# A change to a kernel

A Trainium2 kernel in raw Bass. Each change is traced through the code before it is run; then its result is given, and at the end why.

## The inputs

From the reference program:

~~~python
kernel_name = 'mk_conv_seq_d2_conv_nchw256_r4_4a30dc'
~~~

The reference program's inputs, by name, type and shape:

~~~text
x: float32 [8, 64, 32, 32]
L0_conv_ln1_scale: float32 [64]
L0_conv_ln1_bias: float32 [64]
L0_conv_w_qkv: float32 [64, 192]
L0_conv_b_qkv: float32 [192]
L0_conv_w_proj: float32 [64, 64]
L0_conv_b_proj: float32 [64]
L0_conv_rel_bias_table: float32 [225, 8]
L0_conv_ln2_scale: float32 [64]
L0_conv_ln2_bias: float32 [64]
L0_conv_w_mlp1: float32 [64, 256]
L0_conv_b_mlp1: float32 [256]
L0_conv_w_mlp2: float32 [256, 64]
L0_conv_b_mlp2: float32 [64]
L1_conv_pw1_w: float32 [64, 64]
L1_conv_pw1_b: float32 [64]
L1_conv_fc1_w: float32 [128, 64]
L1_conv_fc1_b: float32 [128]
L1_conv_fc2_w: float32 [64, 128]
L1_conv_fc2_b: float32 [64]
L1_conv_off_w: float32 [6, 64]
L1_conv_off_b: float32 [6]
L1_conv_dw3: float32 [64, 1, 3, 3]
L1_conv_dw5: float32 [64, 1, 5, 5]
L1_conv_dw7: float32 [64, 1, 7, 7]
L1_conv_pw_w: float32 [64, 192]
L1_conv_pw_b: float32 [64]
~~~

## The kernel

This version passes the check below. Parts that the changes do not touch are left out, as marked.

~~~python
import numpy as np
import concourse.bass as bass
from concourse import mybir
from contextlib import ExitStack
B, C, H, W = 8, 64, 32, 32
WS, NH, HD = 8, 8, 8
NB4 = B // 2
PIX = H * W
COLS = NB4 * PIX
G = 512
NG = COLS // G
NW = G // (WS * WS)
T = WS * WS
# ... lines 14 to 16 left out
TAP = 7
PAD = TAP // 2
PATCH = WS * (2 * WS - 1)
PW = W + 2 * PAD
PIMG = PW * (H + 2 * PAD)
SHIFTS = 128 // KS
# ... lines 23 to 29 stand in the diff
_bh, _c = _p // C, _p % C
def _valid():
    v = np.zeros((128, len(KERNELS), NKT), np.float32)
    for i, k in enumerate(KERNELS):
        o = (TAP - k) // 2
        for shift in range(SHIFTS):
            for t in range(NKT):
# ... lines 37 to 58 left out
_WEIGHTS = {"vec": 16, "proj_w": 128, "mlp2_w": 2 * C, "pw1_w": 128, "fc1_w": 2 * C, "fc2_w": C, "off_w": 6,
            "off_bias": 6, "fc2_bias": C, "fuse_w": 3 * C, "taps": 3 * NTAP}
_RAW = {"qkv": 3 * 128, "proj": 128, "mlp1": HIDDEN}
# ... lines 62 to 72 left out
def conv_seq_kernel(nc, d, out):
# ... lines 74 to 76 left out
    with ctx:
        attention_memory = ExitStack()
        def sb(name, shape, dt=F32, stack=ctx):
            return stack.enter_context(nc.sbuf_tensor(name, shape, dt))
        def sem(name):
            return ctx.enter_context(nc.semaphore(name))
        consts = sb("consts", [128, NCONST])
        center_average = sb("center_average", [128, 2, 128], F32R)
# ... lines 85 to 87 left out
        x = sb("x", [128, COLS])
        x1 = x2 = x
        weights = sb("weights", [128, NWEIGHT])
# ... lines 91 to 93 left out
        vec = weight("vec")
# ... lines 95 to 100 left out
        qkv_w = sb("qkv_w", [128, 3, 128])
        mlp1_w = sb("mlp1_w", [128, 2, HIDDEN], F32R)
        qkv_bias = sb("qkv_bias", [128, 3])
        q_bias = sb("q_bias", [128, 1])
        proj_bias = sb("proj_bias", [128, 1])
        mlp1_bias = sb("mlp1_bias", [128, 2])
        eps = sb("eps", [128, 1])
        square_logvar = sb("square_logvar", [128, 2, G])
# ... lines 109 to 115 stand in the diff
        r_sum = sb("r_sum", [128, NG])
        gaps = sb("gaps", [128, 2, B])
        def at(name, shape, dt=F32):
            return sb(name, shape, dt, attention_memory)
# ... lines 120 to 142 left out
        images = sb("images", [128, 2, NB4, PIMG], F32R)
        shifted = sb("shifted", [128, 2, 2, SIMG], F32R)
        conv_w0 = sb("conv_w0", [128, 2, NKT, 128], F32R)
# ... lines 146 to 157 stand in the diff
            n, a0, out = 2 * nb, 0, {}
            for name, shape in (("off_products", (n, 6)), ("greater", (n, C)), ("equal", (n, C)), ("diag", (n, C)),
                                ("score_rep", (SHIFTS, KS)), ("live", (3, n, NTAP)), ("score_row", (C,)), ("offset", (n, 6)),
# ... lines 161 to 163 left out
                out[name] = space[:, a0:a0 + size].rearrange(f"p ({dims}) -> p {dims}", **dict(zip("abc", shape)))
                a0 += size
            return out
# ... lines 167 to 173 stand in the diff
            "x_high", "ac_x1", "po_pick", "x_low", "square_low", "x1_low", "square2_low", "dv_whole2", "dv_high2",
# ... lines 175 to 181 stand in the diff
        HIDDEN0, MLP, PW1, GATE, CONV0 = 3, 1, (7, 2), 0, 3
        def x_view(g, s):
            base = g * G + s * (G // 2)
# ... lines 185 to 187 left out
        def image_rows(part, n, b4, half):
            img = images[:, part, bass.ds(b4, 1), :].rearrange("p b (y x) -> p (b y) x", x=PW)
            return img[:, PAD + half * 16:PAD + half * 16 + 16, PAD:PAD + W]
# ... lines 191 to 193 left out
        def factors(b4, bh, m):
            o = (TAP - KERNELS[m]) // 2
            shape = [128, NKT // TAP, KERNELS[m], C]
# ... lines 197 to 199 left out
        def odd_row_weights(copy, bh, part, shifts):
            w = conv_w[bh][:, part].bitcast(F32)
            for shift in shifts:
                if shift > 0:
                    ins = copy(conv_w[bh][shift * KS:(shift + 1) * KS, part, :, C:], w[(shift - 1) * KS:shift * KS, :, 0:C])
                else:
                    ins = copy(conv_w[bh][0:KS, part, TAP:, C:], w[128 - KS:, 0:TAP, 0:C])
            return ins
        GATE_STEPS, GATE_PE, GATE_ACT = 19, 3, 4
        MAX_BANKS = (MAX0, MAX0 + 1, MISC1)
# ... lines 210 to 217 left out
        def low_of_x1(engine, c):
            engine.wait_ge(S["ac_x1"], c + 1)
            low_part(engine, x1[:, bass.ds(c * G, G)], parts[:, 0, :], parts[:, 1, :]).then_inc(S["x1_low"], 1)
        def low_of_square2(engine, c):
            engine.wait_ge(S["ac_sq2"], c + 1)
            low_part(engine, square2, parts[:, 0, :], parts[:, 1, :]).then_inc(S["square2_low"], 1)
        def low_of_square(engine):
# ... lines 225 to 231 stand in the diff
            def load_x(b4, columns, done):
                for bh in range(2):
                    sp.dma_start(x[bh * C:(bh + 1) * C, b4 * PIX + columns.start:b4 * PIX + columns.stop],
                                 d["x"][bh * NB4 + b4, :, columns]).then_inc(done, 16)
            load_x(0, slice(0, G), S["x_first"])
            sp.dma_start(consts[:, NFIRST:], d["consts"][:, NFIRST:]).then_inc(S["consts_in"], 16)
            side = 2 * WS - 1
            run = ((WS - 1) * side + WS) * NH
            for n, name in enumerate(("rel_flipped", "rel_table")):
                src = bass.AP(d[name].tensor, d[name].offset, [[side * NH, WS], [NH, WS], [1, run]])
                sp.dma_start(rel_raw[:, n, :, :].rearrange("p f h -> p (f h)")[:, 0:run], src).then_inc(S["rel_in"], 16)
            nqkv = _RAT["qkv"][1]
            sp.dma_start(raw[:, nqkv:], d["raw"][:, nqkv:]).then_inc(S["raw_in"], 16)
# ... lines 245 to 248 left out
            def spread_keys(n):
                sp.wait_ge(S["ac_k_high"], n + 1)
                if n == 0:
                    sp.wait_ge(S["k_heads_zeroed"], 1)
                else:
                    sp.wait_ge(S["pe_max"], NW * n)
                for h in range(NH):
                    sp.dma_start(of_head(k_heads, h)[:, h, :].bitcast(F32).rearrange("p (s c) -> p s c", s=2),
                                 of_head(k_parts, h)[:, n % 2, :, 0, :].bitcast(F32)).then_inc(S["k_heads_in"], 16)
            def spread_parts(n, half):
                if n == 0:
                    sp.wait_ge(S["zeroed"], ZERO_Q_HEADS)
                else:
                    sp.wait_ge(S["pe_scores"], NW * (n - 1) + (half + 1) * NW // 2)
                sp.wait_ge(S["dv_k_low"], n + 1)
                for bh in range(2):
                    r = slice(bh * C, (bh + 1) * C)
                    sp.dma_start(k_blocks[r, half, :, :, bh * T:(bh + 1) * T].bitcast(F32).rearrange("p l w t -> p (l w) t"),
                                 k_parts[r, n % 2, half, :, :].bitcast(F32).rearrange("p l (w t) -> p (l w) t", t=T)
                                 ).then_inc(S[f"k_blocks_in{half}"], 16)
                sp.wait_ge(S["dv_q_low"], n + 1)
                some = slice(half * G // 2, (half + 1) * G // 2)
                for h in range(NH):
                    sp.dma_start(of_head(q_heads, h)[:, :, h, some].bitcast(F32), of_head(q_parts, h)[:, n % 2, half, :, :].bitcast(F32)
                                 ).then_inc(S[f"q_heads_in{half}"], 16)
# ... lines 274 to 277 left out
            for b4 in range(2, NB4):
                load_x(b4, slice(0, PIX), S[f"x_in{b4}"])
            for g in range(NG - 1):
                for half in range(2):
                    spread_parts(g + 1, half)
# ... lines 283 to 289 stand in the diff
            def store(b4, bh):
                sp.wait_ge(S["dv_result"], 2 * b4 + bh + 1)
                sp.dma_start(out[bass.ds(bh * NB4 + b4, 1), :, :].rearrange("b c f -> (b c) f"),
# ... lines 293 to 295 left out
            with sp.Fori(0, NB4 - 1) as i:
                for bh in range(2):
                    sp.wait_ge(S["pe_conv"], 2 * i + bh + 1)
                    copy_images(i + 1, bh)
                    store(i, bh)
            for bh in range(2):
                store(NB4 - 1, bh)
            sp.wait_ge(S["out_done"], 16 * B)
        @block.gpsimd
        def _(pool):
# ... lines 306 to 317 left out
            def step(g, far, after, prev):
                if far is not None:
                    low_of_next_square(far)
                if prev is not None:
                    low_of_x1(pool, prev)
                    low_of_square2(pool, prev)
# ... lines 324 to 331 left out
            with pool.Fori(1, NG // 2 - 2) as i:
                step(2 * i, 2 * i + 2, 2 * i + 3, 2 * i - 1)
                step(2 * i + 1, 2 * i + 3, 2 * i + 4, 2 * i)
            step(NG - 4, NG - 2, NG - 1, NG - 5)
            step(NG - 3, NG - 1, None, NG - 4)
# ... lines 337 to 346 stand in the diff
                pool.wait_ge(S["ac_relu"], n + 1)
                pool.tensor_tensor(image_rows(1, n, b4, half), relu_out[:, half, :].rearrange("p (y x) -> p y x", x=W),
# ... lines 349 to 363 stand in the diff
            act.dma_start(consts[:, 0:NFIRST], d["consts"][:, 0:NFIRST]).then_inc(S["center_in"], 16)
            act.dma_start(vec, d["weights"][:, 0:_WAT["vec"][1]]).then_inc(S["qkv_in"], 16)
            nqkv = _RAT["qkv"][1]
# ... lines 367 to 383 left out
            def inverse_deviation(n):
                act.wait_ge(S["pe_var"], n + 1)
                act.activation(logvar, psum[:, MISC0, :], ACT.Ln, bias=eps[:, 0:1]).then_inc(S["ac_log"], 1)
                act.wait_ge(S["ac_log"], n + 1)
                act.activation(rstd[:], logvar, ACT.Exp, scale=-0.5).then_inc(S["ac_rstd"], 1)
            def evacuate_k(n, par):
                act.wait_ge(S["pe_k"], n + 1)
                if not (isinstance(n, int) and n < 2):
# ... lines 392 to 394 left out
                act.activation(k_parts[:, par, :, 0, :], halves(psum[:, MISC1, :]), ACT.Identity, bias=qkv_bias[:, 1:2]).then_inc(S["ac_k_high"], 1)
            def evacuate_q(n, par):
                act.wait_ge(S["pe_q"], n + 1)
                if not (isinstance(n, int) and n < 2):
                    act.wait_ge(S["q_heads_in0"], 16 * NH * (n - 1))
                    act.wait_ge(S["q_heads_in1"], 16 * NH * (n - 1))
                act.activation(q_parts[:, par, :, 0, :], halves(psum[:, MISC0, :]), ACT.Identity, bias=q_bias[:, 0:1]).then_inc(S["ac_q_high"], 1)
                act.wait_ge(S["ac_q_high"], n + 1)
                if not (isinstance(n, int) and n == 0):
                    act.wait_ge(S["pe_max"], NW * n)
                else:
                    act.wait_ge(S["zeroed"], ZERO_Q_BLOCKS)
                for bh in range(2):
                    r = slice(bh * C, (bh + 1) * C)
                    ins = act.copy(q_blocks[r, :, bh * T:(bh + 1) * T].rearrange("p (s w) t -> p s w t", s=2),
                                   q_parts[r, par, :, 0, :].bitcast(F32).rearrange("p s (w t) -> p s w t", t=T))
# ... lines 411 to 422 left out
            def evacuate_projection(c):
                act.wait_ge(S["pe_proj"], c + 1)
                act.activation(projected[:], psum[:, MISC1, :], ACT.Identity, bias=proj_bias[:, 0:1]).then_inc(S["ac_proj"], 1)
# ... lines 426 to 432 left out
            def inverse_deviation2(c):
                act.wait_ge(S["pe_var2"], c + 1)
                act.activation(logvar2, psum[:, VAR2_LAST if isinstance(c, int) and c == NG - 1 else MISC0, :], ACT.Ln, bias=eps[:, 0:1]).then_inc(S["ac_log2"], 1)
                act.wait_ge(S["ac_log2"], c + 1)
# ... lines 437 to 439 left out
            def step(g, nxt, far, after, prev, par):
# ... lines 441 to 462 left out
                if far is not None:
                    evacuate_k(far, par)
                    evacuate_q(far, par)
# ... lines 466 to 468 left out
            act.dma_start(weights[:, _WAT["vec"][1]:], d["weights"][:, _WAT["vec"][1]:]).then_inc(S["weights_in"], 16)
# ... lines 470 to 489 left out
            with act.Fori(1, NG // 2 - 2) as i:
# ... lines 491 to 496 left out
            def gelu(n, par, blocks=range(4)):
                for m in blocks:
# ... lines 499 to 510 stand in the diff
                               bias=vec[:, 9:10]).then_inc(S["ac_relu"], 1)
            def gate(k):
                mem, n = gates[k], 2 * GATES[k][1]
# ... lines 514 to 521 left out
            def high_weights(u, bh):
                act.wait_ge(S["dv_whole"], u + 1)
                if not (isinstance(u, int) and u < 2):
                    act.wait_ge(S["pe_conv"], u - 1)
                act.copy(conv_w[bh][:, 0, :, 0:C], whole_w[:, bh]).then_inc(S["ac_high"], 1)
                act.wait_ge(S["ac_high"], u + 1)
                odd_row_weights(act.copy, bh, 0, range(SHIFTS))
                act.wait_ge(S["low_weights"], u + 1)
                odd_row_weights(act.copy, bh, 1, range(2)).then_inc(S["ac_odd"], 1)
            gelu(0, 0)
            act.wait_ge(S["pe_pv"], 2 * NG)
            gelu(1, 1, range(0, 2))
# ... lines 534 to 562 stand in the diff
                for bh in range(2):
                    high_weights(2 * b4 + bh, bh)
        @block.tensor
        def _(pe):
            def over_channels(bank, which):
                for part in range(2):
                    ins = pe.matmul(psum[:, bank, :], center_average[:, which, :], parts[:, part, :], start=part == 0, stop=part == 1)
                return ins
            def centered(n):
                pe.wait_ge(S["x_low"], n + 1)
                if not (isinstance(n, int) and n == 0):
                    pe.wait_ge(S["dv_normed"], n)
                if not (isinstance(n, int) and n < 4):
                    pe.wait_ge(S["dv_whole2"], n - 3)
                over_channels(NORM, 0).then_inc(S["pe_xc"], 1)
            def variance(n):
                pe.wait_ge(S["square_low"], n + 1)
                if not (isinstance(n, int) and n == 0):
                    pe.wait_ge(S["dv_q_low"], n)
                over_channels(MISC0, 1).then_inc(S["pe_var"], 1)
            def keys(n):
                pe.wait_ge(S["dv_normed"], n + 1)
                if not (isinstance(n, int) and n == 0):
                    pe.wait_ge(S["dv_max"], NW * (n - 1) + 6)
                pe.matmul(psum[:, MISC1, :], qkv_w[:, 1, :], normed[:], start=True, stop=True).then_inc(S["pe_k"], 1)
            def queries(n):
                if not (isinstance(n, int) and n < 3):
                    pe.wait_ge(S["ac_log2"], n - 2)
# ... lines 591 to 596 left out
            def scores_for_max(n, w):
# ... lines 598 to 602 left out
                elif w == 2:
                    pe.wait_ge(S["dv_k_low"], n + 1)
                    if not (isinstance(n, int) and n < 2):
                        pe.wait_ge(S["ac_proj"], n - 1)
# ... lines 607 to 613 left out
            def scores(g, w):
                if w == 0:
                    pe.wait_ge(S["dv_minus"], g + 1)
                if not (isinstance(g, int) and NW * g + w < 2):
                    pe.wait_ge(S["ac_probs"], NW * g + w - 1)
                if w % (NW // 2) == 0:
                    half = w // (NW // 2)
                    pe.wait_ge(S[f"k_blocks_in{half}"], 32 * (g + 1))
                    pe.wait_ge(S[f"q_heads_in{half}"], 16 * NH * (g + 1))
# ... lines 623 to 628 left out
            def weighted_values(g, quad, par):
                pe.wait_ge(S["ac_v"], 4 * (g + 1))
                pe.wait_ge(S["ac_probs"], NW * g + 4 * quad + 4)
                if not (isinstance(g, int) and g == 0 and quad == 0):
                    pe.wait_ge(S["dv_att"], 2 * g + quad)
                for p in range(4):
                    for hh in range(2):
                        for j in range(4):
                            w, head = 4 * quad + p, 4 * hh + j
                            at = (w * NH + head) * 32 - 16 * hh
                            pe.matmul(psum[32 * j:32 * j + 32, PV, p * T:(p + 1) * T], v_blocks[:, par, at:at + 32],
# ... lines 640 to 648 left out
            def projection(c):
                pe.wait_ge(S["dv_att"], 2 * (c + 1))
                pe.wait_ge(S["dv_k_low"], c + 3 if not isinstance(c, int) or c + 3 < NG else NG)
                pe.matmul(psum[:, MISC1, :], proj_w, attended[:], start=True, stop=True).then_inc(S["pe_proj"], 1)
            def centered2(c):
                pe.wait_ge(S["x1_low"], c + 1)
                if not isinstance(c, int) or c + 3 < NG:
                    pe.wait_ge(S["dv_normed"], c + 4)
                else:
                    pe.wait_ge(S["dv_whole2"], c)
                over_channels(NORM, 0).then_inc(S["pe_xc2"], 1)
            def variance2(c):
# ... lines 661 to 667 stand in the diff
                    pe.wait_ge(S["ac_log2"], c)
                else:
                    pe.wait_ge(S["ac_log"], c + 4)
                over_channels(bank, 1).then_inc(S["pe_var2"], 1)
            def step(g, nxt, far, prev, par):
# ... lines 673 to 689 left out
                weighted_values(g, 0, par)
# ... lines 691 to 708 left out
                weighted_values(g, 1, par)
# ... lines 710 to 713 left out
            for m in range(3):
                ins = pe.matmul(psum[:, PV, m:m + 1], qkv_raw[:, m, :], vec[:, 1:2], start=True, stop=True)
# ... lines 716 to 719 left out
            for f in range(2):
                pe.matmul(psum[:, PV, 3 + f:4 + f], mlp1_raw[0:C, f * 128:(f + 1) * 128], vec[0:C, 3:4], start=True, stop=True)
# ... lines 722 to 739 left out
            with pe.Fori(1, NG // 2 - 2) as i:
# ... lines 741 to 744 left out
            step(NG - 2, NG - 1, None, NG - 3, 0)
            step(NG - 1, None, None, NG - 2, 1)
            def mlp1(n, blocks=range(4)):
# ... lines 748 to 762 stand in the diff
                            pe.wait_ge(S["ac_gelu"], 4 * n + 2 * bh + 2)
                        ins = pe.matmul(psum[bh * C:(bh + 1) * C, MLP, :], mlp2_w[:, f, :], hidden[:, par, 2 * bh + f, :],
                                        start=f == 0, stop=f == 1)
                ins.then_inc(S["pe_mlp2"], 1)
            def pointwise1(n, half):
                pe.wait_ge(S["dv_x2"], n + 1)
                pe.matmul(psum[:, PW1[half], :], pw1_w, x2[:, bass.ds(n * G, G)], start=True, stop=True).then_inc(S["pe_pw1"], 1)
            def gate_means(k):
                mem, n = gates[k], 2 * GATES[k][1]
                pe.wait_ge(S["gate_dve"], k * GATE_STEPS + 3)
                pe.matmul(psum[:, GATE, 8:8 + 6 * n], ones, mem["off_products"].rearrange("p b t -> p (b t)"), start=True, stop=True)
                pe.matmul(psum[:, GATE, 0:n], fc1_w, gaps[:, 0, 2 * GATES[k][0]:2 * GATES[k][0] + n], start=True,
                          stop=True).then_inc(S["gate_pe"], 1)
            def gate_scores(k):
                mem, n = gates[k], 2 * GATES[k][1]
                pe.wait_ge(S["gate_dve"], k * GATE_STEPS + 4)
                pe.matmul(psum[0:n, GATE, 64:64 + C], mem["fc1_out"], fc2_w, start=True, stop=True).then_inc(S["gate_pe"], 1)
            def gate_spread(k):
                mem, n = gates[k], 2 * GATES[k][1]
# ... lines 782 to 784 left out
                pe.matmul(psum[:, GATE, 0:n], mem["score_rep"][0:n], consts[0:n, a:a + n], start=True, stop=True).then_inc(S["gate_pe"], 1)
            mlp1(0)
            mlp1(1, range(0, 2))
# ... lines 788 to 815 stand in the diff
                    pe.wait_ge(S["po_no_row"], 2)
                    pe.wait_ge(S["ac_odd"], u + 1)
                    pe.wait_ge(S["dv_odd"], u + 1)
                    pe.wait_ge(S[f"shift_in{bh}"], 16 * SHIFTS * (b4 + 1))
                    if not (isinstance(b4, int) and b4 == 0):
                        pe.wait_ge(S["dv_result"], u - 1)
                for t in tiles:
                    y, x0 = t // TAP * SHIFTS, t % TAP
                    for w_part, part in ((0, 0), (0, 1), (1, 0)):
                        img = shifted[:, bh, part, :].rearrange("p (y x) -> p y x", x=PW)
                        ins = pe.matmul(psum[:, CONV0 + bh, :], conv_w[bh][:, w_part, t, :], img[:, y:y + H - 1:2, x0:x0 + W],
# ... lines 827 to 839 stand in the diff
        @block.vector
        def _(dve):
            dve.memset(eps[:], EPS1).then_inc(S["eps_set"], 1)
# ... lines 843 to 852 left out
            dve.tensor_scalar(qkv_w[:, 0, :], qkv_raw[:, 0, :], vec[:, 0:1], SCALE, ALU.mult, ALU.mult)
            dve.tensor_scalar(qkv_w[:, 1:3, :], qkv_raw[:, 1:3, :], vec[:, 0:1], None, ALU.mult)
            dve.wait_ge(S["pe_qkv_bias"], 1)
            dve.tensor_tensor(qkv_bias[:], psum[:, PV, 0:3], vec[:, 4:7], ALU.add).then_inc(S["dv_qkv_bias"], 1)
            dve.wait_ge(S["dv_qkv_bias"], 1)
            dve.tensor_scalar(q_bias[:], qkv_bias[:, 0:1], SCALE, None, ALU.mult).then_inc(S["qkv_ready"], 1)
            def other_weights():
                dve.wait_ge(S["raw_in"], 16)
                dve.wait_ge(S["pe_biases"], 1)
                dve.tensor_scalar(mlp1_raw, mlp1_raw, vec[:, 2:3], None, ALU.mult).then_inc(S["dv_scaled"], 1)
# ... lines 863 to 866 left out
                dve.tensor_tensor(mlp1_bias[:], psum[:, PV, 3:5], vec[:, 11:13], ALU.add)
                dve.tensor_tensor(proj_bias[:], psum[:, PV, 5:6], vec[:, 7:8], ALU.add).then_inc(S["weights_ready"], 1)
# ... lines 869 to 886 left out
            def k_low(n, par):
                dve.wait_ge(S["ac_k_high"], n + 1)
                dve.scalar_tensor_tensor(k_parts[:, par, :, 1, :], halves(psum[:, MISC1, :]), qkv_bias[:, 1:2],
                                         k_parts[:, par, :, 0, :].bitcast(F32), ALU.add, ALU.subtract).then_inc(S["dv_k_low"], 1)
            def q_low(n, par):
                dve.wait_ge(S["ac_q_high"], n + 1)
                dve.scalar_tensor_tensor(q_parts[:, par, :, 1, :], halves(psum[:, MISC0, :]), q_bias[:, 0:1],
                                         q_parts[:, par, :, 0, :].bitcast(F32), ALU.add, ALU.subtract).then_inc(S["dv_q_low"], 1)
# ... lines 895 to 911 left out
            def add_residual(c):
                dve.wait_ge(S["ac_proj"], c + 1)
                for s in range(2):
                    ins = dve.tensor_tensor(x_view(c, s), stripe(projected, s), x_view(c, s), ALU.add)
                ins.then_inc(S["dv_x1"], 1)
# ... lines 917 to 926 stand in the diff
                    r = slice(bh * C, (bh + 1) * C)
                    ins = dve.tensor_copy(normed2[r, bh, bass.ds(c * G, G)], rstd2[r, :])
                ins.then_inc(S["dv_high2"], 1)
            def low_of_normed2(c, bh):
                dve.wait_ge(S["dv_high2"], c + 1)
                r, other = slice(bh * C, (bh + 1) * C), slice((1 - bh) * C, (2 - bh) * C)
                low_part(dve, rstd2[r, :], normed2[r, bh, bass.ds(c * G, G)], normed2[other, bh, bass.ds(c * G, G)]
                         ).then_inc(S["dv_normed2"], 1)
            def step(g, nxt, far, prev, older, par):
                if older is not None:
                    high_of_normed2(older)
                    for bh in range(2):
                        low_of_normed2(older, bh)
                if prev is not None:
                    add_residual(prev)
# ... lines 942 to 951 left out
                if prev is not None:
                    normalise2(prev)
                if far is not None:
                    k_low(far, par)
                    q_low(far, par)
# ... lines 957 to 973 left out
            with dve.Fori(1, NG // 2 - 2) as i:
                step(2 * i, 2 * i + 1, 2 * i + 2, 2 * i - 1, 2 * i - 2, 0)
                step(2 * i + 1, 2 * i + 2, 2 * i + 3, 2 * i, 2 * i - 1, 1)
            step(NG - 4, NG - 3, NG - 2, NG - 5, NG - 6, 0)
# ... lines 978 to 994 stand in the diff
                dve.tensor_reduce(r_sum[:, bass.ds(n, 1)], relu_out[:, half, :], AX.X, ALU.add).then_inc(S["dv_rsum"], 1)
            def step_done(k, n):
                dve.wait_ge(S["gate_dve"], k * GATE_STEPS + n)
            def gate_means(k):
                mem, (b0, nb) = gates[k], GATES[k]
                dve.wait_ge(S["zeroed"], NZERO)
                dve.wait_ge(S["dv_hsum"], 2 * (b0 + nb))
                dve.wait_ge(S["dv_rsum"], 2 * (b0 + nb))
                for i, sums in enumerate((h_sum, r_sum)):
                    ins = dve.tensor_reduce(mem["pooled"][:, i, :], sums[:, 2 * b0:2 * (b0 + nb)].rearrange("p (b s) -> p b s", s=2),
                                            AX.X, ALU.add)
                ins.then_inc(S["gate_dve"], 1)
                step_done(k, 1)
                for bh in range(2):
                    r = slice(bh * C, (bh + 1) * C)
                    at = slice(2 * b0 + bh, 2 * (b0 + nb), 2)
                    dve.tensor_scalar(gaps[r, 1, at], mem["pooled"][r, 1, :], 1.0 / PIX, None, ALU.mult)
                    ins = dve.tensor_scalar(gaps[r, 0, at], mem["pooled"][r, 0, :], 1.0 / PIX, vec[r, 9:10], ALU.mult, ALU.add)
                ins.then_inc(S["gate_dve"], 1)
                step_done(k, 2)
                full = [128, 2 * nb, 6]
                dve.tensor_tensor(mem["off_products"], gaps[:, 1, 2 * b0:2 * (b0 + nb)].unsqueeze(2).to_broadcast(full),
                                  off_w.unsqueeze(1).to_broadcast(full), ALU.mult).then_inc(S["gate_dve"], 1)
            def gate_hidden(k):
                mem, n = gates[k], 2 * GATES[k][1]
                dve.wait_ge(S["gate_pe"], k * GATE_PE + 1)
                dve.tensor_scalar(mem["fc1_out"], psum[:, GATE, 0:n], vec[:, 13:14], 0.0, ALU.add, ALU.max).then_inc(S["gate_dve"], 1)
            def gate_scores(k):
                mem, n = gates[k], 2 * GATES[k][1]
                row = mem["score_row"][0:n]
                dve.wait_ge(S["gate_pe"], k * GATE_PE + 2)
                dve.tensor_tensor(row, psum[0:n, GATE, 64:64 + C], fc2_bias[0:n], ALU.add).then_inc(S["gate_dve"], 1)
                dve.tensor_tensor(mem["offset"], psum[:, GATE, 8:8 + 6 * n].rearrange("p (b t) -> p b t", t=6),
                                  off_bias.unsqueeze(1).to_broadcast([128, n, 6]), ALU.add).then_inc(S["gate_dve"], 1)
            def gate_spread(k):
                mem, n = gates[k], 2 * GATES[k][1]
# ... lines 1031 to 1036 left out
            def gate_mask(k):
                mem, n = gates[k], 2 * GATES[k][1]
                greater, equal = mem["greater"], mem["equal"]
                dve.wait_ge(S["gate_pe"], k * GATE_PE + 3)
                dve.tensor_copy(mem["score_col"], psum[:, GATE, 0:n]).then_inc(S["gate_dve"], 1)
                step_done(k, 9)
                col = mem["score_col"].unsqueeze(2).to_broadcast([128, n, C])
                every = psum[:, GATE, 128:128 + n * C].rearrange("p (b c) -> p b c", c=C)
                dve.tensor_tensor(equal, every, col, ALU.is_equal).then_inc(S["gate_dve"], 1)
                dve.tensor_tensor(greater, every, col, ALU.is_gt)
                step_done(k, 10)
                dve.tensor_tensor(equal, equal, const("earlier").unsqueeze(1).to_broadcast([128, n, C]), ALU.mult).then_inc(S["gate_dve"], 1)
                step_done(k, 11)
                dve.tensor_tensor(greater, greater, equal, ALU.add).then_inc(S["gate_dve"], 1)
                step_done(k, 12)
                dve.tensor_reduce(mem["rank"], greater, AX.X, ALU.add).then_inc(S["gate_dve"], 1)
                step_done(k, 13)
                dve.tensor_scalar(mem["rank"], mem["rank"], float(KS), None, ALU.is_lt).then_inc(S["gate_dve"], 1)
            def gate_taps(k):
                mem, n = gates[k], 2 * GATES[k][1]
                mine = tap_w[:, :, 2 * GATES[k][0]:2 * GATES[k][0] + n, :]
                dve.wait_ge(S["gate_act"], k * GATE_ACT + 4)
                dve.tensor_scalar(mem["gain"], mem["gain"], 1.0, None, ALU.add).then_inc(S["gate_dve"], 1)
                step_done(k, 15)
                full = [128, 3, n, NTAP]
                by_kernel = lambda v, i: v.rearrange("p b (m two) -> p m b two", two=2)[:, :, :, i:i + 1].to_broadcast(full)
                dve.tensor_tensor(mine, taps.unsqueeze(2).to_broadcast(full), by_kernel(mem["gain"], 0), ALU.mult
                                  ).then_inc(S["gate_dve"], 1)
                dve.tensor_tensor(mem["live"], const("valid").rearrange("p (m t) -> p m t", t=NTAP).unsqueeze(2).to_broadcast(full),
                                  mem["rank"].unsqueeze(1).unsqueeze(3).to_broadcast(full), ALU.mult).then_inc(S["gate_dve"], 1)
                step_done(k, 16)
                dve.tensor_tensor(mine, mine, by_kernel(mem["shift"], 1), ALU.add).then_inc(S["gate_dve"], 1)
                step_done(k, 18)
                dve.tensor_tensor(mine, mine, mem["live"], ALU.mult).then_inc(S["gate_dve"], 1)
                step_done(k, 19)
            def whole_weights(b4, bh):
                u = 2 * b4 + bh
                dve.tensor_tensor(taps_window(whole_w[:, bh], 2), *factors(b4, bh, 2), ALU.mult)
                dve.tensor_tensor(product5[:], *factors(b4, bh, 1), ALU.mult)
                dve.tensor_tensor(product3[:], *factors(b4, bh, 0), ALU.mult).then_inc(S["dv_product"], 1)
                dve.wait_ge(S["dv_product"], 2 * u + 1)
                window = taps_window(whole_w[:, bh], 1)
                dve.tensor_tensor(window, window, product5[:], ALU.add).then_inc(S["dv_product"], 1)
                dve.wait_ge(S["dv_product"], 2 * u + 2)
                window = taps_window(whole_w[:, bh], 0)
                dve.tensor_tensor(window, window, product3[:], ALU.add).then_inc(S["dv_whole"], 1)
            def low_weights(b4, bh):
                dve.wait_ge(S["ac_high"], 2 * b4 + bh + 1)
                low_part(dve, whole_w[:, bh], conv_w[bh][:, 0, :, 0:C], conv_w[bh][:, 1, :, 0:C]).then_inc(S["low_weights"], 1)
                dve.wait_ge(S["low_weights"], 2 * b4 + bh + 1)
                odd_row_weights(dve.tensor_copy, bh, 1, range(2, SHIFTS)).then_inc(S["dv_odd"], 1)
            def result(b4, bh):
                dve.wait_ge(S["pe_conv"], 2 * b4 + bh + 1)
                r = slice(bh * C, (bh + 1) * C)
                image = x2[r, bass.ds(b4 * PIX, PIX)].rearrange("p (y two x) -> p y two x", two=2, x=W)
                for parity in range(2):
                    rows = image[:, :, parity, :]
# ... lines 1094 to 1126 stand in the diff
            gate_mask(1)
            gate_taps(1)
            whole_weights(1, 1)
            result(0, 1)
            low_weights(1, 1)
            for b4 in range(2, NB4):
                for bh in range(2):
                    whole_weights(b4, bh)
                    result(b4 - 1, bh)
                    low_weights(b4, bh)
            result(NB4 - 1, 0)
            result(NB4 - 1, 1)
# ... lines 1139 to 1146 left out
def _layout(inputs):
# ... lines 1148 to 1150 left out
    for k in KERNELS:
        o = (TAP - k) // 2
        w = np.pad(a[f"{L1}dw{k}"][:KS, 0], ((0, 0), (o, o + 1), (o, o)))
        kernels.append(w.reshape(KS, NKT // TAP, SHIFTS, TAP).transpose(2, 0, 1, 3).reshape(128, NTAP))
# ... lines 1155 to 1164 left out
    vec = [(r, 0, by_channel) for r in halves] + [(0, 11, a[L0 + "b_mlp1"].reshape(2, 128).T), (0, 13, a[L1 + "fc1_b"].reshape(128, 1))]
    table = a[L0 + "rel_bias_table"]
    return {
        "x": a["x"].reshape(B, C, PIX),
        "consts": _constants(),
        "weights": _pack(_WEIGHTS, {
            "vec": vec,
# ... lines 1172 to 1202 left out
~~~

## The check

Each version is built for the chip and then run in the instruction-level simulator with its race detector on. The run must end, and the outputs must be finite and agree with the reference within bounds. A version can fail by a data race, a semaphore race, a deadlock, NaN or inf, wrong values, a read of memory that it has not written, or a refusal by the build. The simulator fills memory that was never written with NaN and refuses most reads of bytes that still belong to an earlier tile.

## Change 1, to the kernel above

~~~diff
--- before.py
+++ after.py
@@ -23,7 +23,7 @@
 NKT = (TAP + 1) // SHIFTS * TAP
 SIMG = PW * (PIMG // PW - (SHIFTS - 1))
 NTAP = NKT
-GATES = ((0, NB4 // 2), (NB4 // 2, NB4 // 2))
+GATES = ((0, 1), (1, NB4 - 1))
 EPS1 = 1e-5
 SCALE = float(HD) ** -0.5
 _p = np.arange(128)
@@ -109,7 +109,7 @@
         square, logvar = square_logvar[:, 0, :], square_logvar[:, 1, :]
         square_logvar2 = sb("square_logvar2", [128, 2, G])
         square2, logvar2 = square_logvar2[:, 0, :], square_logvar2[:, 1, :]
-        mlp_out, relu_out = square_logvar, square_logvar2
+        relu_out = square_logvar
         maxima = sb("maxima", [128, NW * NH])
         maxima_t = sb("maxima_t", [128, T])
         h_sum = sb("h_sum", [128, NG])
@@ -146,12 +146,13 @@
         before_v = 2 * NH * G + 4 * G + NH * G + 2 * G + NW * 128 + 3 * NH * T + 128 + NW * NH * T
         small = sb("small", [128, before_v - 2 * NB4 * PIMG - 4 * SIMG - 2 * NKT * 128])
         hidden = sb("hidden", [128, 2, 4, G])
-        gate0_memory, gate1_memory = sb("gate0_memory", [128, 1600]), sb("gate1_memory", [128, 1600])
+        gate0_memory = sb("gate0_memory", [128, 1024])
+        product5 = sb("product5", [128, 2, 5, C])
+        product3 = sb("product3", [128, 2, 3, C])
+        gate1_memory = sb("gate1_memory", [128, 2048])
+        whole_w = sb("whole_w", [128, 2, NKT, C])
         conv_w1 = sb("conv_w1", [128, 2, NKT, 128], F32R)
         conv_w = (conv_w0, conv_w1)
-        whole_w = sb("whole_w", [128, 2, NKT, C])
-        product5 = sb("product5", [128, 2, 5, C])
-        product3 = sb("product3", [128, 2, 3, C])
         tap_w = small[:, 0:3 * B * NTAP].rearrange("p (m b t) -> p m b t", m=3, b=B)
         ones = small[:, 3 * B * NTAP:3 * B * NTAP + 128]
         def gate_memory(space, nb):
@@ -167,7 +168,7 @@
         gates = (gate_memory(gate0_memory[:], GATES[0][1]), gate_memory(gate1_memory[:], GATES[1][1]))
         psum = ctx.enter_context(nc.psum_tensor("psum", [128, 8, 512], F32))
         NORM, MISC0, MISC1, MAX0, PROB0, PV = 0, 1, 2, 3, 5, 7
-        VAR2_LAST = MISC1
+        VAR2_LAST = 6
         S = {n: sem(n) for n in (
             "zeroed", "k_heads_zeroed", "v_zeroed", "eps_set", "center_in", "consts_in", "x_first", "x_in0", "x_in1", "x_in2", "x_in3", "qkv_in", "raw_in", "weights_in", "rel_in",
             "pe_qkv_bias", "dv_qkv_bias", "qkv_ready", "pe_biases", "weights_ready", "dv_rel_high", "rel_ready", "dv_center", "dv_scaled", "dv_high",
@@ -175,7 +176,7 @@
             "pe_xc", "pe_var", "pe_q", "pe_k", "pe_v", "pe_max", "pe_maxt", "pe_scores", "pe_pv", "pe_proj", "pe_xc2", "pe_var2",
             "ac_sq", "ac_log", "ac_rstd", "ac_q_high", "ac_k_high", "ac_v", "ac_probs", "ac_proj", "ac_sq2", "ac_log2", "ac_rstd2",
             "dv_normed", "dv_k_low", "dv_q_low", "k_heads_in", "q_blocked", "k_blocks_in0", "k_blocks_in1", "q_heads_in0", "q_heads_in1", "dv_max", "dv_maxt", "dv_minus", "dv_inv", "dv_att", "dv_x1", "dv_normed2",
-            "pe_mlp1", "pe_mlp2", "pe_pw1", "ac_gelu", "ac_mlp", "ac_relu", "dv_x2", "dv_hsum", "dv_rsum",
+            "pe_mlp1", "pe_mlp2", "pe_pw1", "ac_gelu", "ac_relu", "dv_x2", "dv_hsum", "dv_rsum",
             "po_images",
             "gate_dve", "gate_pe", "gate_act", "dv_product", "dv_whole", "po_no_row", "ac_high", "ac_odd", "low_weights", "dv_odd",
             "shift_in0", "shift_in1", "pe_conv", "dv_result", "out_done")}
@@ -225,7 +226,7 @@
             low_part(engine, square, parts[:, 0, :], parts[:, 1, :]).then_inc(S["square_low"], 1)
         def halves(t):
             return t.rearrange("p (s c) -> p s c", s=2)
-        ZERO_Q_BLOCKS, ZERO_Q_HEADS, NZERO = 1, 4, 5
+        ZERO_Q_BLOCKS, ZERO_Q_HEADS, NZERO, NBORDER = 1, 4, 5, 3
         block = ctx.enter_context(nc.Block())
         @block.sync
         def _(sp):
@@ -283,7 +284,7 @@
                 if g + 2 < NG:
                     spread_keys(g + 2)
             def copy_images(b4, bh):
-                sp.wait_ge(S["po_images"], NB4 + 2 * b4 + 2)
+                sp.wait_ge(S["po_images"], NBORDER + 2 * b4 + 2)
                 for r in range(SHIFTS):
                     src = images[bh * C:bh * C + KS, :, bass.ds(b4, 1), r * PW:r * PW + SIMG].rearrange("p l b f -> p (l b) f")
                     sp.dma_start(shifted[r * KS:(r + 1) * KS, bh, :, :].bitcast(F32), src.bitcast(F32)).then_inc(S[f"shift_in{bh}"], 16)
@@ -337,10 +338,12 @@
             step(NG - 2, None, None, NG - 3)
             step(NG - 1, None, None, NG - 2)
             pool.wait_ge(S["pe_scores"], NW * NG)
-            for b4 in range(NB4):
-                for part in range(2):
-                    ins = pool.memset(images[:, part, b4, :].bitcast(F32), 0.0)
-                ins.then_inc(S["po_images"], 1)
+            every = images[:].rearrange("p l b f -> p (l b) f").bitcast(F32)
+            edge = PAD * PW + PAD
+            pool.memset(every[:, :, 0:edge], 0.0).then_inc(S["po_images"], 1)
+            pool.memset(every[:, :, edge + W:edge + W + (H - 1) * PW].rearrange("p i (y x) -> p i y x", x=PW)[:, :, :, 0:2 * PAD], 0.0
+                        ).then_inc(S["po_images"], 1)
+            pool.memset(every[:, :, PIMG - edge:], 0.0).then_inc(S["po_images"], 1)
             pool.wait_ge(S["pe_pv"], 2 * NG)
             pool.memset(ones, 1.0).then_inc(S["zeroed"], 1)
             def low_image(n, b4, half):
@@ -349,15 +352,11 @@
                                    image_rows(0, n, b4, half).bitcast(F32), ALU.subtract).then_inc(S["po_images"], 1)
             def no_row(bh):
                 pool.memset(conv_w[bh][0:KS, :, 0:TAP, C:].bitcast(F32), 0.0).then_inc(S["po_no_row"], 1)
-            with pool.Fori(0, NB4 - 2) as b4:
-                for half in range(2):
-                    low_image(2 * b4 + half, b4, half)
             no_row(0)
-            low_image(NG - 4, NB4 - 2, 0)
-            low_image(NG - 3, NB4 - 2, 1)
+            for n in range(NG - 1):
+                low_image(n, n // 2, n % 2)
             pool.wait_ge(S["pe_mlp1"], 4 * NG)
             no_row(1)
-            low_image(NG - 2, NB4 - 1, 0)
             low_image(NG - 1, NB4 - 1, 1)
         @block.scalar
         def _(act):
@@ -499,12 +498,9 @@
                     act.wait_ge(S["pe_mlp1"], 4 * n + m + 1)
                     act.activation(hidden[:, par, m, :], psum[:, HIDDEN0 + m, :], ACT.Gelu,
                                    bias=mlp1_bias[:, m % 2:m % 2 + 1]).then_inc(S["ac_gelu"], 1)
-            def evacuate_mlp(n, par):
-                act.wait_ge(S["pe_mlp2"], n + 1)
-                act.activation(mlp_out[:, par, :], psum[:, MLP, :], ACT.Identity, bias=vec[:, 8:9]).then_inc(S["ac_mlp"], 1)
             def relu(n, b4, half):
                 act.wait_ge(S["pe_pw1"], n + 1)
-                act.wait_ge(S["po_images"], n + NB4 - 1)
+                act.wait_ge(S["po_images"], n + NBORDER - 1)
                 bank = psum[:, PW1[half], :]
                 act.activation(relu_out[:, half, :], bank, ACT.Relu, bias=vec[:, 9:10])
                 act.activation(image_rows(0, n, b4, half), bank.rearrange("p (y x) -> p y x", x=W), ACT.Relu,
@@ -534,29 +530,27 @@
             evacuate_projection(NG - 1)
             gelu(1, 1, range(2, 4))
             high_of_x1(NG - 1)
-            evacuate_mlp(0, 0)
+            gelu(2, 0, range(0, 2))
             square_of_centered2(NG - 1)
+            gelu(2, 0, range(2, 4))
+            relu(0, 0, 0)
             load_tables(LN_AND_EXP)
             inverse_deviation2(NG - 1)
             load_tables(GELU)
-            with act.Fori(0, NG // 2 - 2) as i:
-                gelu(2 * i + 2, 0)
-                evacuate_mlp(2 * i + 1, 1)
-                relu(2 * i, i, 0)
-                gelu(2 * i + 3, 1)
-                evacuate_mlp(2 * i + 2, 0)
-                relu(2 * i + 1, i, 1)
-            gelu(NG - 2, 0)
-            evacuate_mlp(NG - 3, 1)
+            gelu(3, 1)
+            relu(1, 0, 1)
+            gelu(4, 0)
+            relu(2, 1, 0)
+            gelu(5, 1)
             gate(0)
-            relu(NG - 4, NB4 - 2, 0)
-            gelu(NG - 1, 1)
-            evacuate_mlp(NG - 2, 0)
-            relu(NG - 3, NB4 - 2, 1)
-            evacuate_mlp(NG - 1, 1)
-            relu(NG - 2, NB4 - 1, 0)
+            relu(3, 1, 1)
+            gelu(6, 0)
+            relu(4, 2, 0)
+            gelu(7, 1)
+            relu(5, 2, 1)
             high_weights(0, 0)
-            relu(NG - 1, NB4 - 1, 1)
+            relu(6, 3, 0)
+            relu(7, 3, 1)
             high_weights(1, 1)
             gate(1)
             with act.Fori(1, NB4) as b4:
@@ -661,7 +655,7 @@
                 pe.wait_ge(S["square2_low"], c + 1)
                 bank = MISC0
                 if isinstance(c, int) and c == NG - 1:
-                    pe.wait_ge(S["ac_proj"], c + 1)
+                    pe.wait_ge(S["ac_gelu"], 12)
                     bank = VAR2_LAST
                 elif isinstance(c, int) and c + 3 >= NG:
                     pe.wait_ge(S["dv_q_low"], NG)
@@ -748,15 +742,18 @@
                 pe.wait_ge(S["dv_normed2"], 2 * n + 2)
                 for m in blocks:
                     bh, f = m // 2, m % 2
-                    if not (isinstance(n, int) and n == 0):
+                    if n > 0:
                         pe.wait_ge(S["ac_gelu"], 4 * n + m - 3)
+                    if n == 3 and HIDDEN0 + m == VAR2_LAST:
+                        pe.wait_ge(S["ac_log2"], NG)
                     for part in range(2):
                         ins = pe.matmul(psum[:, HIDDEN0 + m, :], mlp1_w[:, part, f * 128:(f + 1) * 128],
                                         normed2[:, bh, bass.ds(n * G, G)], start=part == 0, stop=part == 1)
                     ins.then_inc(S["pe_mlp1"], 1)
             def mlp2(n, par):
-                if not (isinstance(n, int) and n == 0):
-                    pe.wait_ge(S["ac_mlp"], n)
+                pe.wait_ge(S["ac_log2"], NG - 1)
+                if n > 0:
+                    pe.wait_ge(S["dv_x2"], n)
                 for f in range(2):
                     for bh in range(2):
                         if f == 0:
@@ -788,28 +785,33 @@
             projection(NG - 1)
             mlp1(1, range(2, 4))
             mlp2(0, 0)
+            mlp1(2)
             centered2(NG - 1)
+            mlp2(1, 1)
             variance2(NG - 1)
-            with pe.Fori(0, NG // 2 - 2) as i:
-                mlp1(2 * i + 2)
-                mlp2(2 * i + 1, 1)
-                pointwise1(2 * i, 0)
-                mlp1(2 * i + 3)
-                mlp2(2 * i + 2, 0)
-                pointwise1(2 * i + 1, 1)
-            mlp1(NG - 2)
-            mlp2(NG - 3, 1)
+            pointwise1(0, 0)
+            mlp1(3)
+            mlp2(2, 0)
+            pointwise1(1, 1)
+            mlp1(4)
+            mlp2(3, 1)
+            pointwise1(2, 0)
+            mlp1(5)
             gate_means(0)
+            mlp2(4, 0)
             gate_scores(0)
-            pointwise1(NG - 4, 0)
-            mlp1(NG - 1, range(0, 2))
+            pointwise1(3, 1)
+            mlp1(6, range(0, 2))
             gate_spread(0)
-            mlp1(NG - 1, range(2, 4))
-            mlp2(NG - 2, 0)
-            pointwise1(NG - 3, 1)
-            mlp2(NG - 1, 1)
-            pointwise1(NG - 2, 0)
-            pointwise1(NG - 1, 1)
+            mlp1(6, range(2, 4))
+            mlp2(5, 1)
+            pointwise1(4, 0)
+            mlp1(7)
+            mlp2(6, 0)
+            pointwise1(5, 1)
+            mlp2(7, 1)
+            pointwise1(6, 0)
+            pointwise1(7, 1)
             def convolve(b4, bh, tiles=range(NKT)):
                 u = 2 * b4 + bh
                 if tiles[0] == 0:
@@ -827,13 +829,14 @@
                                         start=t == 0 and w_part + part == 0, stop=t == NKT - 1 and w_part == 1)
                 if tiles[-1] == NKT - 1:
                     ins.then_inc(S["pe_conv"], 1)
-            convolve(0, 0, range(0, 12))
+            convolve(0, 0, range(0, 7))
             gate_means(1)
-            convolve(0, 0, range(12, NKT))
+            convolve(0, 0, range(7, 11))
             gate_scores(1)
-            convolve(0, 1, range(0, 7))
+            convolve(0, 0, range(11, NKT))
+            convolve(0, 1, range(0, 2))
             gate_spread(1)
-            convolve(0, 1, range(7, NKT))
+            convolve(0, 1, range(2, NKT))
             with pe.Fori(1, NB4) as b4:
                 for bh in range(2):
                     convolve(b4, bh)
@@ -917,10 +920,10 @@
             def normalise2(c):
                 dve.wait_ge(S["ac_rstd2"], c + 1)
                 dve.tensor_tensor(rstd2[:], psum[:, NORM, :], rstd2[:], ALU.mult).then_inc(S["dv_whole2"], 1)
-            def add_mlp(n, par):
-                dve.wait_ge(S["ac_mlp"], n + 1)
+            def add_mlp(n):
+                dve.wait_ge(S["pe_mlp2"], n + 1)
                 mine = x2[:, bass.ds(n * G, G)]
-                dve.tensor_tensor(mine, mlp_out[:, par, :], mine, ALU.add).then_inc(S["dv_x2"], 1)
+                dve.scalar_tensor_tensor(mine, psum[:, MLP, :], vec[:, 8:9], mine, ALU.add, ALU.add).then_inc(S["dv_x2"], 1)
             def high_of_normed2(c):
                 dve.wait_ge(S["dv_whole2"], c + 1)
                 for bh in range(2):
@@ -978,17 +981,14 @@
             step(NG - 3, NG - 2, NG - 1, NG - 4, NG - 5, 1)
             step(NG - 2, NG - 1, None, NG - 3, NG - 4, 0)
             step(NG - 1, None, None, NG - 2, NG - 3, 1)
+            add_residual(NG - 1)
             high_of_normed2(NG - 2)
+            low_of_x1(dve, NG - 1)
+            add_mlp(0)
+            low_of_square2(dve, NG - 1)
             for bh in range(2):
                 low_of_normed2(NG - 2, bh)
-            add_residual(NG - 1)
-            low_of_x1(dve, NG - 1)
-            add_mlp(0, 0)
-            low_of_square2(dve, NG - 1)
-            normalise2(NG - 1)
-            high_of_normed2(NG - 1)
-            for bh in range(2):
-                low_of_normed2(NG - 1, bh)
+            add_mlp(1)
             def pool_image(n, b4, half):
                 dve.wait_ge(S["ac_relu"], n + 1)
                 dve.tensor_reduce(h_sum[:, bass.ds(n, 1)], psum[:, PW1[half], :], AX.X, ALU.add).then_inc(S["dv_hsum"], 1)
@@ -1094,33 +1094,40 @@
                     made = psum[parity * C:(parity + 1) * C, CONV0 + bh, :].rearrange("p (y x) -> p y x", x=W)
                     ins = dve.scalar_tensor_tensor(rows, made, vec[parity * C:(parity + 1) * C, 10:11], rows, ALU.add, ALU.add)
                 ins.then_inc(S["dv_result"], 1)
-            with dve.Fori(0, NG // 2 - 2) as i:
-                add_mlp(2 * i + 1, 1)
-                pool_image(2 * i, i, 0)
-                add_mlp(2 * i + 2, 0)
-                pool_image(2 * i + 1, i, 1)
+            pool_image(0, 0, 0)
+            normalise2(NG - 1)
+            high_of_normed2(NG - 1)
+            for bh in range(2):
+                low_of_normed2(NG - 1, bh)
+            add_mlp(2)
+            pool_image(1, 0, 1)
+            add_mlp(3)
             gate_means(0)
+            pool_image(2, 1, 0)
             gate_hidden(0)
+            add_mlp(4)
             gate_scores(0)
             gate_spread(0)
-            add_mlp(NG - 3, 1)
+            pool_image(3, 1, 1)
+            add_mlp(5)
             gate_mask(0)
             gate_taps(0)
-            pool_image(NG - 4, NB4 - 2, 0)
-            add_mlp(NG - 2, 0)
-            pool_image(NG - 3, NB4 - 2, 1)
-            add_mlp(NG - 1, 1)
-            dve.wait_ge(S["pe_mlp1"], 4 * NG)
+            pool_image(4, 2, 0)
+            add_mlp(6)
             whole_weights(0, 0)
+            pool_image(5, 2, 1)
+            add_mlp(7)
             low_weights(0, 0)
+            pool_image(6, 3, 0)
+            pool_image(7, 3, 1)
+            gate_means(1)
             whole_weights(0, 1)
-            low_weights(0, 1)
-            pool_image(NG - 2, NB4 - 1, 0)
-            pool_image(NG - 1, NB4 - 1, 1)
-            gate_means(1)
             gate_hidden(1)
             gate_scores(1)
+            low_weights(0, 1)
             gate_spread(1)
+            gate_mask(1)
+            gate_taps(1)
             whole_weights(1, 0)
             result(0, 0)
             low_weights(1, 0)
~~~

### Trace

**Step 1. Hunks in order.**
- `GATES` becomes `((0, 1), (1, NB4 - 1))`: gate 0 serves b4=0, gate 1 serves b4=1..3.
- `relu_out` moves to `square_logvar`; `mlp_out` goes.
- The memories after `hidden` are resized and reordered.
- `VAR2_LAST` goes from bank 2 to bank 6; `ac_mlp` goes; `NBORDER` = 3 is added.
- Pool: three border memsets replace four full-image ones; `no_row(0)` moves up.
- ACT: `evacuate_mlp` goes and the order is unrolled.
- PE: `variance2` waits on `ac_gelu` 12; `mlp1`/`mlp2` get new waits; the order is unrolled.
- DVE: `add_mlp` reads bank 1 directly; the tail is reordered; `gate_mask(1)` and `gate_taps(1)` are inserted before `whole_weights(1, 0)`.

**Step 2. Gate memory and banks.** Gate 0 has n=2, gate 1 has n=6. The printed shapes for n=6 sum to 36 + 3·384 + 128 + 252 + 64 + 36 = 1668 of 2048 words; those for n=2 to 684 of 1024. The remaining fields are left out; those used elsewhere are small. In PSUM, `128:128 + n * C` ends at 512 for n=6, exactly one bank, and the offsets end at 44, below 64. With KS=32, as the four shifts suggest, old memories after `hidden` took 9600 words and new ones 9472, so space shrinks.

**Step 3. Borders.** PW=38, PIMG=1444, edge=117. The first memset covers 0..116. The second starts at 149 and takes six words in each of 31 rows: right columns of rows 3..33, left columns of rows 4..34. The third starts at 1327, which is row 34 column 35. The interior is untouched and no border word is missed. `relu(n)` waits for `n + NBORDER - 1`: n=0 waits 2, which already implies `pe_scores` NW·NG; n=2 waits 4, which is `low_image(0)` done, so Pool has read `relu_out` half 0. `copy_images` waits 3+2·b4+2, both low images of b4. These close.

**Step 4. Bank 6.** Does variance collide with the MLP? `pe.wait_ge(S["ac_gelu"], 12)` means every gelu of n=0..2 has read its bank. The next write there is `mlp1(3)` with m=3, which waits `ac_log2` NG. ACT reaches that Ln after `relu(0)`, which needs `pointwise1(0, 0)`; PE issues it before `mlp1(3)`. No cycle.

**Step 5. Bank 1.** `mlp2(0)` waits `ac_log2` NG-1, so the Ln of NG-2 has read bank 1. Later trips wait `dv_x2` n, the DVE read by `add_mlp(n-1)`. `scalar_tensor_tensor` has one PSUM tensor, one SBUF tensor and a pointer scalar, so it is within the PSUM page's one-tensor-input rule.

**Step 6. Banks 7 and 2.** `pointwise1(n)` waits `dv_x2` n+1. n=2: `add_mlp(2)` follows `pool_image(0)`. n=5: `add_mlp(5)` follows `pool_image(3)`. n=7: `add_mlp(7)` follows `pool_image(5)`. Each pool image waited for `ac_relu`, so the ACT reads are finished too.

**Step 7. The removed `dve.wait_ge(S["pe_mlp1"], 4 * NG)`.** `whole_weights(0, 0)` now follows `add_mlp(6)`, which waits `pe_mlp2` 7. PE issues `mlp1(7)` before `mlp2(6, 0)`, and the Trainium skill's TensorE page says matmuls complete in program order. So all mlp1 reads are done.

**Step 8. Gate 0 order.** ACT's `gate(0)` precedes `relu(3)`, and DVE now does `pool_image(3)` before `gate_mask(0)`. A hang would need `gate` to wait for a mask step; its waits are left out. DVE's means, hidden, scores and spread of gate 0 need only relus up to n=2, so these give no cycle.

**Step 9. The last hunk against what follows it.** The hunk covers old lines 1094 to 1126: 33 lines, ending at `low_weights(1, 0)`. The listing continues, unchanged, with `gate_mask(1)`, `gate_taps(1)`, `whole_weights(1, 1)`. No hunk removes those two calls. New DVE order is therefore: `gate_spread(1)`, `gate_mask(1)`, `gate_taps(1)`, `whole_weights(1, 0)`, `result(0, 0)`, `low_weights(1, 0)`, `gate_mask(1)`, `gate_taps(1)`, `whole_weights(1, 1)`. Gate 1 is masked and tapped twice.

**Step 10. Semaphore values on the second call.** GATE_STEPS=19. The first gate 1 pass ends with `step_done(k, 19)`, so `gate_dve` is 38. In the second call `gate_pe` ≥ 6 already holds. `dve.tensor_copy(mem["score_col"], ...)` raises `gate_dve` to 39 upon completion. Then `step_done(k, 9)` waits for 28, which 38 meets before the copy completes. The next instruction, `dve.tensor_tensor(equal, every, col, ALU.is_equal)`, reads the `score_col` just being written, with no wait that covers it.

Is DVE queue order enough? The VectorE page says that the DRAIN does not make a same-engine read after write safe and that AWS's compiler treats one as needing a semaphore, and the code waits after every such step. In the same way `step_done(k, 10)` to `step_done(k, 13)` wait for 29..32, all already passed, so `equal`, `greater` and `rank` are each read straight after an uncovered write.

**Step 11. Values as well.** The second `gate_taps(1)` runs `mem["gain"] + 1.0` in place again. ACT's `gate(1)` is called once, so the gain is 1 too high when the tap weights for b4=1..3 are remade. `whole_weights(1, 0)` used the first set; `whole_weights(1, 1)` and all of b4=2,3 use the wrong one. That gives finite wrong outputs even were ordering kept.

**Step 12. Weighing.** The memory, bank and order changes in steps 2 to 7 close on printed lines; step 8 leaves a small doubt over hidden waits. The repeated gate 1 calls are certain on every schedule. The race on `score_col` comes during the run, before any output is compared, so it should be met ahead of the wrong taps. The forecast is a data race on DVE's own read after write, with wrong values as the second candidate.

Verdict before the run: it fails with a data race (chance of passing: 3 in 100).

### Result

The version failed with a data race.

~~~text
RaceCondition: Single-core race (core 0)
READ(gate1_memory) without proper synchronization with prior op WRITE(gate1_memory) which is DVE instruction #323, but this READ is only synchronized with DVE instructions through #320.
Prior Instruction I-3771 : DVE TensorCopy wait:S[gate_pe]>=6 out=[dt.float32@gate1_memory_set+1752:[[2048, 128], [1, 6]]] in=[dt.float32@psum_set:[[4096, 128], [1, 6]]]  update:S[gate_dve]++1
Current Instruction I-3773 : DVE TensorTensor wait:S[gate_dve]>=28 out=[dt.float32@gate1_memory_set+420:[[2048, 128], [1, 384]]] in=[dt.float32@psum_set+128:[[4096, 128], [1, 384]], dt.float32@gate1_memory_set+1752:[[2048, 128], [1, 6], [0, 64]]] op=AluOpType.is_equal  update:S[gate_dve]++1
~~~

## Trying a fix

Steps 9 and 10 found this: I-3771, write #323, is the second pass's `score_col` copy, and I-3773's wait for 28 covers only through #320. The repair must keep one pass, the earlier, because `whole_weights(1, 0)` needs gate 1's taps; the later pair goes.

~~~diff
--- before.py
+++ after.py
@@ -1132,6 +1132,4 @@
             result(0, 0)
             low_weights(1, 0)
-            gate_mask(1)
-            gate_taps(1)
             whole_weights(1, 1)
             result(0, 1)
~~~

With one pass, `gate_dve` stands at 28 when gate 1's `score_col` copy is due to raise it, so each `step_done(1, n)` again covers its write, and the gain is raised once. PE and ACT already call gate 1 once each, so no count changes. What remains is a fault hidden behind the stop, in the later convolutions or the values; the printed orders and waits close, so a pass is likely. Chance of passing: 89 in 100.

The patched version passed the check.

The pass confirms that one gate 1 pass, the earlier, is enough; the patched version was not run on a chip. Deleting the pair cures the fault, adds no order and gives up nothing. "`gate_dve` stands at 28 when gate 1's `score_col` copy is due to raise it" is off by one: it stands at 27, and the copy makes it 28. "I-3773's wait for 28 covers only through #320" is wrong as well: 28 is the count of the first pass's copy, an earlier instruction. By the printed order, and with four shifts, the cover through #320 comes from the wait on `low_weights` in `low_weights(1, 0)`; two odd-row copies (#321 and #322) and the second `score_col` copy (#323) follow it. No other gate call is doubled. The other hunks were not tested alone.

## Why change 1 failed

The VectorE skill page decides it: DRAIN does not make a same-engine read after write safe. Before the change, one call per gate made the count awaited by `step_done(k, 9)` name that copy's own increment.

A chip may be harmed: the page measures stale reads, though in other instruction pairs, and the doubled `+ 1.0` would spoil later taps (not run).

The trace in hindsight. The forecast was right. Steps 9 and 10 decided it: 33 lines of hunk end at `low_weights(1, 0)`, and 38 passes the wait for 28.

Step 1 is false in "three border memsets replace four full-image ones": the old loop ran 4 images times 2 parts, eight memsets with four increments.

Step 2's field total rested on left-out lines, so step 12 is wrong that steps 2 to 7 all close on printed lines. Step 8's ACT `gate` waits are left out too, as steps 8 and 12 say. The patched version keeps that layout and order, so its run settles both doubts in the simulator only. Step 11's second fault, the doubled `+ 1.0`, went with the same deletion.

To carry over. When a diff moves calls earlier, read the unchanged lines just past the hunk for the old copy, and check that waits on absolute counts such as `k * GATE_STEPS + n` still name the increment they are meant for if a helper runs twice.
